# A change to a kernel

A Trainium2 kernel in raw Bass. Each change is traced through the code before it is run; then its result is given, and at the end why.

## The inputs

From the reference program:

~~~python
kernel_name = 'mk_cond_resid_d2_seqx_r2_fb6e60'
~~~

The reference program's inputs, by name, type and shape:

~~~text
x: float32 [8, 512, 512]
cond_1024: float32 [8, 512]
L0_cond_Wx: float32 [512, 2048]
L0_cond_Wh: float32 [512, 2048]
L0_cond_b: float32 [2048]
L1_cond_conv_b: float32 [512]
L1_cond_Wp: float32 [512, 128]
L1_cond_bp: float32 [128]
L1_cond_Ws: float32 [512, 64]
L1_cond_bs: float32 [64]
L1_cond_A_log: float32 [64]
L1_cond_dt_log: float32 [64]
L1_cond_Wo: float32 [64, 512]
L1_cond_bo: float32 [512]
~~~

## The kernel

This version passes the check below. Parts that the changes do not touch are left out, as marked.

~~~python
import concourse.bass as bass
from concourse import mybir
from contextlib import ExitStack
def lstm_ssm_kernel(nc: bass.Bass, x, cond, Wx, Wh, b, conv_b, Wp, bp, Ws, bs, A_log, dt_log, Wo, bo, out):
    f32 = mybir.dt.float32
    f32r = mybir.dt.float32r
    f16 = mybir.dt.float16
    bf16 = mybir.dt.bfloat16
    i32 = mybir.dt.int32
    ALU = mybir.AluOpType
    ACT = mybir.ActivationFunctionType
    NB, T, D, H, G, N = 8, 512, 512, 512, 4, 64
    KC = D // 128
    TB = 32
    NBLK = T // TB
    COLS = NB * TB
    TAPS = 8
    HALO = (TAPS - 1) * NB
    ROW = HALO + COLS
    TT = TB // 2
    NG = T // TT
    TS = 8
    SC = 4096.0
    XR = 4
    HS = 4
    SERIES = 7
    ctx = ExitStack()
    with ctx:
        def sb(name, shape, dt=f32):
            return ctx.enter_context(nc.sbuf_tensor(name, shape, dt))
        def bank(name):
            return ctx.enter_context(nc.psum_tensor(name, [128, 512], f32))
        def sem(name):
            return ctx.enter_context(nc.semaphore(name))
# ... lines 35 to 44 left out
        yt = sb("yt", [128, XR, KC, ROW])
        h32 = sb("h32", [128, KC, HS, NB])
# ... lines 47 to 49 left out
        ot = sb("ot", [128, 2, D])
# ... lines 51 to 54 left out
        woa = sb("woa", [N + 1, D])
# ... lines 56 to 60 left out
        ident = sb("ident", [128, 128])
        diag = sb("diag", [128, 128])
        ones = sb("ones", [128, 128], f32r)
        top = sb("top", [128, 8])
# ... lines 65 to 76 left out
        w2 = sb("w2", [N, COLS])
# ... lines 78 to 80 left out
        ys = sb("ys", [N + 1, 2, COLS])
# ... lines 82 to 84 left out
        scratch = nc.dram_tensor("xw_rows", [2, KC, 128, 512], f32, kind="Internal").ap()
        rec = [bank("recA"), bank("recB")]
        pw = [bank("pw0"), bank("pw1")]
# ... lines 88 to 90 left out
        po = bank("po")
# ... lines 92 to 99 left out
        s_out = [sem(f"s_out{i}") for i in range(2)]
        s_zero, s_ident = sem("s_zero"), sem("s_ident")
        s_os = [sem(f"s_os{q}") for q in range(2)]
        s_h32 = [sem(f"s_h32{q}") for q in range(2)]
        s_rec = [sem(f"s_rec{q}") for q in range(2)]
        s_xtr, s_xmm = sem("s_xtr"), sem("s_xmm")
        s_umm, s_bcmm, s_omm, s_cbmm = sem("s_umm"), sem("s_bcmm"), sem("s_omm"), sem("s_cbmm")
        s_vt, s_st, s_bits, s_top, s_raw = (sem(n) for n in ("s_vt", "s_st", "s_bits", "s_top", "s_raw"))
        s_tr = [sem(f"s_tr{q}") for q in range(2)]
        s_add = [sem(f"s_add{q}") for q in range(2)]
# ... lines 110 to 115 left out
        s_yadd, s_halo, s_wpk, s_cb = sem("s_yadd"), sem("s_halo"), sem("s_wpk"), sem("s_cb")
# ... lines 117 to 120 left out
        s_dtv, s_drive, s_scan, s_ys = sem("s_dtv"), sem("s_drive"), sem("s_scan"), sem("s_ys")
        s_tg = [sem(f"s_tg{q}") for q in range(2)]
        s_tc = [sem(f"s_tc{q}") for q in range(2)]
        s_seed = [sem(f"s_seed{q}") for q in range(2)]
        s_whi, s_whi_d = sem("s_whi"), sem("s_whi_d")
        s_xev, s_wev, s_oev = sem("s_xev"), sem("s_wev"), sem("s_oev")
        s_abs, s_pos, s_ssig, s_ct, s_usb = (sem(n) for n in ("s_abs", "s_pos", "s_ssig", "s_ct", "s_usb"))
        convb_col = lambda c: vecT[:, 16 + c:17 + c]
        cond_col = lambda k, c: vecT[:, 20 + 4 * k + c:21 + 4 * k + c]
# ... lines 130 to 135 left out
        def steps_of(a, m, i):
            return a[:, TB * m + TT * i:TB * m + TT * i + TT, :]
        brow = [xs[z:z + 1, :, :].rearrange("p c n -> p (c n)") for z in (0, 32)]
        def tile_bank(g, c):
            return (pw[0], pw[1], pu, po)[c] if g == 0 else pw[c % 2]
        rawx = [xs[:, :, :].rearrange("p c n -> p (c n)"),
                yt[:, 2:4, :, :].rearrange("p m k r -> p (m k r)")[:, 0:G * H],
                wlo[:, 0:2, :, :].rearrange("p k c f -> p (k c f)").bitcast(f32),
                wlo[:, 2:4, :, :].rearrange("p k c f -> p (k c f)").bitcast(f32)]
        rawm = [r.rearrange("p (g c j u) -> p c j g u", g=G, c=KC, j=4) for r in rawx]
        WX = (2, 0, 3, 1)
        def due(t, first, rate, count):
            return range(max(0, (t - first) * rate), min(count, (t - first + 1) * rate))
        LAST = NBLK - 2
        pieces = [(n, 0, TB) for n in range(NBLK - 1)] + [(NBLK - 1, a, e) for a, e in ((0, 16), (16, 32))]
        NP = len(pieces)
        pieces_of = {n: [i for i, p in enumerate(pieces) if p[0] == n] for n in range(NBLK)}
        MANY = (4, 6, 12)
        EARLY = 8
        def span(i):
            n, a, e = pieces[i]
            return n, a, e, NB * (e - a)
        def conv_order(i):
            n, a, e, cols = span(i)
            if i < NP - 1:
                return [(c, k, a, e) for k in range(TAPS) for c in range(KC)]
            reach = [min(e, e - HS + TAPS - 1 - k) for k in range(TAPS)]
            return ([(c, k, a, reach[k]) for k in range(TAPS) for c in range(KC)] +
                    [(c, k, reach[k], e) for k in range(TAPS) for c in range(KC) if reach[k] < e])
        def rcp_parts(key):
            return 1 if key < 2 or span(key - 2)[3] <= COLS // 2 else 4
        rcp_count = [sum(rcp_parts(f) for f in range(key + 1)) for key in range(NP + 2)]
        def soft_order(key):
            return ["abs", "pos", "sig"], ["den"] + ["rcp"] * rcp_parts(key) + ["w", "w2", "top"] + ["term"] * SERIES + ["sum"]
        def post_order(i):
            on_act, on_dve = soft_order(i + 2)
            return ["u"] + on_act + ["c"] + on_dve + ["drive"] + ["scan"] * NB + ["ys"]
        par_order = sum(soft_order(0), []) + ["dtv"] + sum(soft_order(1), []) + ["dtv", "decay"]
        PAR = (6, 3)
        WPK = (14, 2)
        CB = 24
        def x_base(g):
            return TT * (g - 2) + 1
        def ev_when(g):
            return x_base(g) + KC - 1
        dve_load = [0.0] * (2 * T)
        for t in range(HS - 1, T, HS):
            dve_load[t] += 0.2
        for g in range(2, NG):
            for part in range(2):
                dve_load[ev_when(g) + 2 + part] += 0.34
        DVE_COST = {"den": 0.33, "rcp": 0.46, "w": 0.34, "w2": 0.34, "top": 0.34, "term": 0.44, "sum": 0.44,
                    "drive": 0.44, "scan": 0.2, "ys": 0.35}
        conv_when, post_at, u_when, out_when = {}, {}, {}, {}
        begin = T - TB + 1
        for i, (n, a, e) in enumerate(pieces):
            jobs = len(conv_order(i))
            if i < LAST:
                base = TB * n + TB
                slow = i < LAST - 2
                conv_when[i] = [(0, 6, base + 5, 2), (6, jobs, base + 8, 1)] if slow else [(0, jobs, base + 5, 2)]
                u_when[i] = [base + z for z in ((31, 32, 33, 34) if slow else (19, 20, 21, 22))]
                slot = max(conv_when[i][-1][2] + (jobs - conv_when[i][-1][0] - 1) // conv_when[i][-1][3], u_when[i][-1]) + 1
                room = 0.65 if n < NBLK - 5 else 0.9
                post_at[i] = []
                for name in post_order(i):
                    if name == "den":
                        slot += 1
                    while name in DVE_COST and dve_load[slot] + DVE_COST[name] > room:
                        slot += 1
                    dve_load[slot] += DVE_COST.get(name, 0.0)
                    post_at[i].append(slot)
                out_when[n, 0] = (slot + 1, slot + 2, slot + 3)
                out_when[n, 1] = (slot + 4, slot + 5, slot + 6)
                continue
            many = MANY[i - LAST]
            slot = max(begin + 1, TB * n + e)
            if i == NP - 1:
                conv_when[i] = [(0, KC * TAPS, T - HS, EARLY), (KC * TAPS, jobs, T, jobs)]
                u_when[i] = [T] * KC
                slot = T + 1
            else:
                rate = (3, 5)[i - LAST]
                conv_when[i] = [(0, jobs, slot, rate)]
                u_when[i] = [slot + 1] * KC
                slot += (jobs - 1) // rate + 1
            begin = slot
            post_at[i] = [begin + j // many for j in range(len(post_order(i)))]
            slot = begin + (len(post_order(i)) - 1) // many + 2
            if i == LAST:
                out_when[n, 0] = (slot, slot + 1, slot + 2)
                out_when[n, 1] = (slot + 3, slot + 4, slot + 5)
            elif a < TT <= e:
                out_when[n, 0] = (slot, slot + 1, slot + 1)
        out_when[NBLK - 1, 1] = (T + 1, slot, slot)
        END = slot + 1
        pe_load = [0.0] * (END + 1)
# ... lines 233 to 238 left out
        for when in out_when.values():
# ... lines 240 to 259 left out
        def tiles_done(t):
            return [(g, c) for g, c, k, part in project_at[t] if (k, part) == (KC - 1, 3)]
        block = ctx.enter_context(nc.Block())
        @block.sync
        def _(sync):
            def load_x(g):
                sync.wait_ge(s_xtr, g - 1)
                if g == 2:
                    sync.wait_ge(s_bits, 2)
                sync.dma_start(xn[:, g % 2, :], steps_of(x, g // 2, g % 2)).then_inc(s_xn[g % 2], 16)
            def rows_out(g, c):
                sync.wait_ge(s_wev, KC * g + c + 1)
                if c == 0 and g >= 2:
                    for z in range(2):
                        sync.wait_ge(s_seedin[z], 256 * (g - 1))
                sync.dma_start(scratch[g % 2, c, :, :], xs[:, c, :]).then_inc(s_rows[c], 16)
            def rows_back(g, c, z):
                if c == 0:
                    if 2 * g + z >= 2:
                        sync.wait_ge(s_seed[1], TS * (2 * g + z - 1))
                    else:
                        sync.wait_ge(s_whi, z + 1)
                        sync.wait_ge(s_wlo, z + 1)
                sync.wait_ge(s_rows[c], 16 * (g + 1))
                back = scratch[g % 2, c, :, :].rearrange("(t q) (j f) -> j q t f", q=2 * NB, j=4)
                for j in range(4):
                    sync.dma_start(seed[32 * j:32 * j + 2 * NB, z, :, c // 2, 128 * (c % 2):128 * (c % 2) + 128],
                                   back[j, :, TS // 2 * z:TS // 2 * z + TS // 2, :]).then_inc(s_seedin[z], 16)
# ... lines 288 to 319 left out
            for t in range(END):
# ... lines 321 to 330 left out
                for n in range(NBLK):
                    for i in range(2):
                        if out_when[n, i][2] == t:
                            sync.wait_ge(s_oev, 2 * n + i + 1)
                            sync.dma_start(steps_of(out, n, i).rearrange("b t d -> t b d"),
                                           ot[:, i, :]).then_inc(s_out[i], 16)
            for i in range(2):
                sync.wait_ge(s_out[i], 16 * NBLK)
        @block.gpsimd
        def _(pool):
            pool.memset(ident[:, :], 0.0).then_inc(s_zero, 1)
            pool.wait_ge(s_zero, 1)
            pool.affine_select(out=ident[:, :], in_=ident[:, :], compare_op=ALU.not_equal, fill=1.0, base=0,
# ... lines 344 to 350 left out
            for t in range(T):
                pool.wait_ge(s_tg[0], t + 1)
                pool.tensor_scalar(osc[0][:, :], act[0][:, 2, :], 1.0, SC, ALU.add, ALU.mult).then_inc(s_os[0], 1)
                for q in range(2):
                    pool.wait_ge(s_tc[q], t + 1)
# ... lines 356 to 362 left out
        def _(pe):
            def x_transpose(g, k):
                if k == 0:
                    pe.wait_ge(s_xn[g % 2], 16 * (g // 2 + 1))
                    if g:
                        pe.wait_ge(s_xev, g)
                ins = pe.transpose(px[:, 128 * k:128 * k + 128], xn[:, g % 2, 128 * k:128 * k + 128], ident[:, :])
                if k == KC - 1:
                    ins.then_inc(s_xtr, 1)
# ... lines 372 to 387 left out
            def first_project():
                pe.wait_ge(s_smT, 1)
                pe.wait_ge(s_xev, 1)
                for at, k in enumerate(WX):
# ... lines 392 to 394 left out
                    for c in range(KC):
                        ins = pe.matmul(tile_bank(0, c)[:, :], yt[:, 0, k, HALO:HALO + 128], rawm[k][:, c, :, :, :],
                                        start=(at == 0), stop=False)
                        if c == KC - 1:
                            ins.then_inc(s_raw, 1)
                        if at == KC - 1:
                            x_project(0, c, k, 3)
            def recur(t, half, k):
                if half == 0 and k % 2 == 0:
                    pe.wait_ge(s_h[k // 2], t + 1)
                if k == 0:
                    pe.wait_ge(s_seed[half], t + 1)
                for h in (h0b if t == 0 else [hb[(t - 1) % 2]]):
                    for w in (whi, wlo):
# ... lines 409 to 413 left out
                if k == KC - 1:
                    ins.then_inc(s_rec[half], 1)
            def y_u(i, k):
                n, a, e, cols = span(i)
                if k == 0:
                    pe.wait_ge(s_yadd, (TB * n + e - 1) // HS + 1)
                    if i:
                        pe.wait_ge(s_usb, i)
                    else:
                        pe.wait_ge(s_wev, KC)
                for z in range(2):
                    some = slice(z * cols // 2, z * cols // 2 + cols // 2)
                    src = yt[:, n % XR, k, HALO + NB * a:HALO + NB * e]
                    ins = pe.matmul(pu[N * z:N * z + N, some], ws[:, k, :], src[:, some],
                                    start=(k == 0), stop=(k == KC - 1))
                if k == KC - 1:
                    ins.then_inc(s_umm, 1)
            def conv_bias():
                pe.wait_ge(s_late, 16 * 6)
                pe.wait_ge(s_vecT, 1)
                for c in range(KC):
                    ins = pe.matmul(pbc[:, 0:1], wp[:, c, :], convb_col(c), start=(c == 0), stop=(c == KC - 1))
                ins.then_inc(s_cbmm, 1)
            def conv(i, j):
                n, a, e, cols = span(i)
                order = conv_order(i)
                c, k, lo, hi = order[j]
                if j == 0:
                    if i == 0:
                        pe.wait_ge(s_cb, 2)
                        pe.wait_ge(s_wpk, TAPS * KC)
                    else:
                        pe.wait_ge(s_ct, i)
                    pe.wait_ge(s_halo, n + 1)
                last = hi - 1 + k - (TAPS - 1)
                if last >= 0:
                    pe.wait_ge(s_yadd, (TB * n + last) // HS + 1)
                ins = pe.matmul(pbc[:, NB * (lo - a):NB * (hi - a)], wpk[:, k, c, :],
                                yt[:, n % XR, c, NB * (lo + k):NB * (hi + k)],
                                start=(j == 0), stop=(j == len(order) - 1), skip_group_check=True)
                if j == len(order) - 1:
                    ins.then_inc(s_bcmm, 1)
            def o_residual(n, i, c):
                if c == 0:
                    pe.wait_ge(s_yadd, (TB * n + TT * i + TT - 1) // HS + 1)
                    if (n, i) != (0, 0):
                        pe.wait_ge(s_oev, 2 * n + i)
                    else:
                        pe.wait_ge(s_wev, KC)
                pe.matmul(po[:, 128 * c:128 * c + 128], yt[:, n % XR, c, HALO + 128 * i:HALO + 128 * i + 128],
                          ident[:, :], start=(c == 0), stop=False, is_transpose=True)
            def o_matmul(n, i, z):
                if z == 0:
                    pe.wait_ge(s_ys, 1 + max(p for p in pieces_of[n] if pieces[p][1] < TT * i + TT))
                half = slice(D // 2 * z, D // 2 * z + D // 2)
                ins = pe.matmul(po[:, half], ys[:, n % 2, 128 * i:128 * i + 128], woa[:, half],
                                start=False, stop=(z == 1))
                if z == 1:
                    ins.then_inc(s_omm, 1)
            def beside(t):
                for i in range(NP):
                    for k in range(KC):
                        if u_when[i][k] == t:
                            y_u(i, k)
                    for lo, hi, first, rate in conv_when[i]:
                        for j in due(t, first, rate, hi - lo):
                            conv(i, lo + j)
                for n in range(NBLK):
                    for i in range(2):
                        if out_when[n, i][0] == t:
                            for c in range(KC):
                                o_residual(n, i, c)
                        for z in range(2):
                            if out_when[n, i][1 + z] == t:
                                o_matmul(n, i, z)
                for g in range(2, NG):
                    for k in range(KC):
                        if x_base(g) + k == t:
                            x_transpose(g, k)
                for g, c, k, part in project_at[t]:
                    x_project(g, c, k, part)
# ... lines 495 to 525 left out
        def _(act_eng):
# ... lines 527 to 545 left out
            def x_rows(g, c):
                act_eng.wait_ge(s_xmm, KC * g + c + 1)
                if g == 0 and c == 0:
                    act_eng.wait_ge(s_wxl, 2)
                if g:
                    act_eng.wait_ge(s_rows[c], 16 * g)
                dst = xs[:, c, :].rearrange("p (j g u) -> p j g u", j=4, g=G)
                src = tile_bank(g, c)[:, :].rearrange("p (j g u) -> p j g u", j=4, g=G)
                act_eng.activation(dst[:, :, 0:3, :], src[:, :, 0:3, :], ACT.Copy)
                act_eng.activation(dst[:, :, 3, :], src[:, :, 3, :], ACT.Copy, scale=2.0).then_inc(s_wev, 1)
            def seeds(t, q):
                if t % TS == 0 and q == 0:
                    act_eng.wait_ge(s_seedin[t // TS % 2], 256 * (t // TT + 1))
                act_eng.activation(rec[q][:, 0:256], seed[:, t // TS % 2, t % TS // 2, q, :],
                                   ACT.Copy, scale=mask[:, t % 2:t % 2 + 1]).then_inc(s_seed[q], 1)
            def soft(key, name, src, bias, cols):
                if name == "abs":
                    act_eng.activation(av[:, 0:cols], src, ACT.Abs, bias=bias).then_inc(s_abs, 1)
                elif name == "pos":
                    act_eng.activation(sp[:, 0:cols], src, ACT.Relu, bias=bias).then_inc(s_pos, 1)
                elif name == "sig":
                    act_eng.wait_ge(s_abs, key + 1)
                    act_eng.activation(sg[:, 0:cols], av[:, 0:cols], ACT.Sigmoid, scale=-1.0).then_inc(s_ssig, 1)
            def post(i, name):
                n, a, e, cols = span(i)
                half = cols // 2
                if name == "u":
                    act_eng.wait_ge(s_umm, i + 1)
                    if i:
                        act_eng.wait_ge(s_scan, i)
                    else:
                        act_eng.wait_ge(s_dtv, 2)
                        act_eng.wait_ge(s_late, 16 * 6)
                    act_eng.activation(us[:, 0:half], pu[0:N, 0:half], ACT.Identity, bias=smT[:, 2:3])
                    act_eng.activation(us[:, half:cols], pu[N:2 * N, half:cols], ACT.Identity,
                                       bias=smC[N:2 * N, 1:2]).then_inc(s_usb, 1)
                elif name == "c":
                    if i:
                        act_eng.wait_ge(s_ys, i)
                    act_eng.activation(ct[:, 0:cols], pbc[N:2 * N, 0:cols], ACT.Tanh,
                                       bias=smC[N:2 * N, 0:1]).then_inc(s_ct, 1)
                else:
                    if name == "abs":
                        act_eng.wait_ge(s_bcmm, i + 1)
                    soft(i + 2, name, pbc[0:N, 0:cols], smT[:, 0:1], cols)
            def param(j):
                key = 0 if j < par_order.index("dtv") else 1
                col = (4, 3)[key]
                if par_order[j] == "abs":
                    if key:
                        act_eng.wait_ge(s_dtv, 1)
                    else:
                        act_eng.wait_ge(s_smT, 1)
                soft(key, par_order[j], smT[:, col:col + 1], 0.0, 1)
            def o_store(n, i):
                act_eng.wait_ge(s_omm, 2 * n + i + 1)
                if n:
                    act_eng.wait_ge(s_out[i], 16 * n)
                act_eng.activation(ot[:, i, :], po[:, :], ACT.Copy).then_inc(s_oev, 1)
            def beside(t):
                for i in range(NP):
                    order = post_order(i)
                    for j in range(len(order)):
                        if post_at[i][j] == t:
                            post(i, order[j])
                for j in due(t, *PAR, len(par_order)):
                    param(j)
                for n in range(NBLK):
                    for i in range(2):
                        if out_when[n, i][2] == t:
                            o_store(n, i)
                for g in range(2, NG):
                    for part in range(2):
                        if ev_when(g) + part == t:
                            x_evacuate(g, part)
                for g, c in tiles_done(t):
                    x_rows(g, c)
            def gates(t, q):
                act_eng.wait_ge(s_add[q], t + 1)
                act_eng.activation(act[q][:, 0:G, :].rearrange("p g n -> p (g n)"),
                                   pre[q][:, :, :, :].rearrange("p g c b -> p (g c b)"), ACT.Tanh, scale=gain).then_inc(s_tg[q], 1)
            def opened(t):
                act_eng.wait_ge(s_tg[1], t + 1)
                act_eng.activation(osc[1][:, :], act[1][:, 2, :], ACT.Copy, bias=SC, scale=SC).then_inc(s_os[1], 1)
            def tanh_c(t, q):
                act_eng.wait_ge(s_c[q], t + 2)
                act_eng.activation(tc[q][:, :], act[q][:, 4, :], ACT.Tanh, scale=0.5).then_inc(s_tc[q], 1)
            def wx_high(k):
                act_eng.wait_ge(s_wx[k], 16)
                act_eng.activation(wxh[:, k, :], rawx[k], ACT.Copy).then_inc(s_wxh, 1)
            def wh_high(k):
                dst = whi[:, k, :, :].rearrange("p c (g u) -> p g c u", g=G)
                src = wst[k].rearrange("p (g c u) -> p g c u", g=G, u=32)
                act_eng.activation(dst[:, 0:3, :, :], src[:, 0:3, :, :], ACT.Copy, scale=scale[:, 0:1])
                act_eng.activation(dst[:, 3, :, :], src[:, 3, :, :], ACT.Copy, scale=top[:, 7:8]).then_inc(s_whi, 1)
# ... lines 641 to 677 left out
        def _(dve):
            def x_low(g, part):
                m, i = g // 2, g % 2
                if part == 0:
                    dve.wait_ge(s_xev, g + 1)
                    if g >= 2:
                        dve.wait_ge(s_xmm, KC * (g - 1))
                ks = slice(2 * part, 2 * part + 2)
                ins = dve.tensor_tensor(xl[:, g % 2, ks, :], yt[:, m % XR, ks, HALO + 128 * i:HALO + 128 * i + 128],
                                        xh[:, g % 2, ks, :].bitcast(f32), ALU.subtract)
                if part:
                    ins.then_inc(s_xlow, 1)
            def wx_low(k):
                dve.wait_ge(s_wxh, WX.index(k) + 1)
                dve.tensor_tensor(wxl[:, k, :], rawx[k], wxh[:, k, :].bitcast(f32), ALU.subtract).then_inc(s_wxl, 1)
            SCALES = ((slice(0, 3), scale[:, 0:1]), (slice(3, 4), top[:, 7:8]))
            def wh_high(k):
                for some, by in SCALES:
                    ins = dve.tensor_scalar(whi[:, k, :, :].rearrange("p c (g u) -> p g c u", g=G)[:, some, :, :],
                                            wst[k].rearrange("p (g c u) -> p g c u", g=G, u=32)[:, some, :, :],
                                            by, None, ALU.mult)
                ins.then_inc(s_whi_d, 1)
# ... lines 700 to 717 left out
            def open_(t, q):
                dve.wait_ge(s_rec[q], t + 1)
                dve.transpose(tr[q][:, :, :, :, :].rearrange("p c g z b -> p (c g z b)"),
                              rec[q][:, 0:256]).then_inc(s_tr[q], 1)
            def add(t, q):
                dve.wait_ge(s_tr[q], t + 1)
                dve.tensor_tensor(pre[q][:, :, :, :].rearrange("p g c b -> p c g b"), tr[q][:, :, :, 0, :],
                                  tr[q][:, :, :, 1, :], ALU.add).then_inc(s_add[q], 1)
            def product(t, q):
                dve.wait_ge(s_tg[q], t + 1)
                dve.scalar_tensor_tensor(prod[q][:, :, :], act[q][:, 0:2, :], 1.0, act[q][:, 3:5, :],
                                         ALU.add, ALU.mult).then_inc(s_prod[q], 1)
            def cell(t, q):
                dve.wait_ge(s_prod[q], t + 1)
                dve.scalar_tensor_tensor(act[q][:, 4, :], prod[q][:, 1, :], 0.5, prod[q][:, 0, :],
                                         ALU.mult, ALU.add).then_inc(s_c[q], 1)
            def high(t, q):
                dve.wait_ge(s_tc[q], t + 1)
                dve.wait_ge(s_os[q], t + 1)
                dve.tensor_tensor(hb[t % 2][:, 2 * q:2 * q + 2, 0:NB], osc[q][:, :].rearrange("p (c b) -> p c b", c=2),
                                  tc[q][:, :].rearrange("p (c b) -> p c b", c=2), ALU.mult).then_inc(s_hh[q], 1)
            def low(t, q):
                dve.wait_ge(s_h32[q], t + 1)
                dve.wait_ge(s_hh[q], t + 1)
                dve.tensor_tensor(hb[t % 2][:, 2 * q:2 * q + 2, NB:2 * NB], h32[:, 2 * q:2 * q + 2, t % HS, :],
                                  hb[t % 2][:, 2 * q:2 * q + 2, 0:NB], ALU.subtract).then_inc(s_h[q], 1)
            def output(t):
                n = t // TB
                if t == HS - 1:
                    dve.wait_ge(s_raw, KC)
                if t % TB == HS - 1:
                    dve.wait_ge(s_xlow, 2 * n + 1)
                at = HALO + NB * (t % TB - HS + 1)
                y = yt[:, n % XR, :, at:at + HS * NB]
                dve.scalar_tensor_tensor(y, h32[:, :, :, :].rearrange("p k s b -> p k (s b)"), 0.5 / SC, y,
                                         ALU.mult, ALU.add).then_inc(s_yadd, 1)
            def y_halo(n):
                if n == 0:
                    dve.memset(yt[:, 0, :, 0:HALO], 0.0).then_inc(s_halo, 1)
                    return
                dve.wait_ge(s_yadd, TB * n // HS)
                dve.tensor_copy(yt[:, n % XR, :, 0:HALO], yt[:, (n - 1) % XR, :, COLS:ROW]).then_inc(s_halo, 1)
            def scaled(j):
                k, c = j // KC, j % KC
                if j == 0:
                    dve.wait_ge(s_late, 16 * 6)
                dve.tensor_scalar(wpk[:, k, c, :], wp[:, c, :], cond_col(k, c), None, ALU.mult).then_inc(s_wpk, 1)
            def bias_sum():
                dve.wait_ge(s_cbmm, 1)
                dve.tensor_tensor(smT[:, 0:1], smT[:, 0:1], pbc[0:N, 0:1], ALU.add).then_inc(s_cb, 1)
                dve.tensor_tensor(smC[N:2 * N, 0:1], smC[N:2 * N, 0:1], pbc[N:2 * N, 0:1], ALU.add).then_inc(s_cb, 1)
            def soft(key, name, z, cols):
                S = lambda a: a[:, 0:cols]
                if name == "den":
                    dve.wait_ge(s_ssig, key + 1)
                    dve.tensor_scalar(S(av), S(sg), -1.0, 2.0, ALU.mult, ALU.add).then_inc(s_den, 1)
                elif name == "rcp":
                    some = slice(z * cols // rcp_parts(key), (z + 1) * cols // rcp_parts(key))
                    dve.wait_ge(s_den, key + 1)
                    dve.reciprocal(acc[:, some], av[:, some]).then_inc(s_rcp, 1)
                elif name == "w":
                    dve.wait_ge(s_rcp, rcp_count[key])
                    dve.tensor_tensor(S(sg), S(sg), S(acc), ALU.mult).then_inc(s_w, 1)
                elif name == "w2":
                    dve.wait_ge(s_w, key + 1)
                    dve.tensor_tensor(S(w2), S(sg), S(sg), ALU.mult).then_inc(s_w2, 1)
                elif name == "top":
                    dve.wait_ge(s_w2, key + 1)
                    dve.tensor_scalar(S(acc), S(w2), 1.0 / (2 * SERIES + 1), None, ALU.mult).then_inc(s_ser, 1)
                elif name == "term":
                    i = SERIES - 1 - z
                    dve.wait_ge(s_ser, (SERIES + 1) * key + 1 + z)
                    dve.scalar_tensor_tensor(S(acc), S(acc), 1.0 / (2 * i + 1), S(w2) if i else S(sg),
                                             ALU.add, ALU.mult).then_inc(s_ser, 1)
                elif name == "sum":
                    dve.wait_ge(s_ser, (SERIES + 1) * (key + 1))
                    dve.wait_ge(s_pos, key + 1)
                    dve.scalar_tensor_tensor(S(sp), S(acc), 2.0, S(sp), ALU.mult, ALU.add).then_inc(s_sp, 1)
            def post(i, name, z):
                n, a, e, cols = span(i)
                if name == "drive":
                    dve.wait_ge(s_sp, i + 3)
                    dve.wait_ge(s_usb, i + 1)
                    dve.scalar_tensor_tensor(sp[:, 0:cols], sp[:, 0:cols], dtv[:, 0:1], us[:, 0:cols],
                                             ALU.mult, ALU.mult).then_inc(s_drive, 1)
                elif name == "scan":
                    if z == 0:
                        dve.wait_ge(s_drive, i + 1)
                    init = 0.0
                    if i:
                        before = pieces[i - 1][2] - pieces[i - 1][1]
                        init = st[:, (i - 1) % 2, before - 1, z:z + 1]
                    ins = dve.tensor_tensor_scan(st[:, i % 2, 0:e - a, z], dec[:, 0:e - a], sp[:, z:cols:NB], init,
                                                 ALU.mult, ALU.add)
                    if z == NB - 1:
                        ins.then_inc(s_scan, 1)
                elif name == "ys":
                    dve.wait_ge(s_scan, i + 1)
                    dve.wait_ge(s_ct, i + 1)
                    if n >= 2:
                        dve.wait_ge(s_omm, 2 * (n - 2) + 2)
                    dve.tensor_tensor(ys[0:N, n % 2, NB * a:NB * e], ct[:, 0:cols],
                                      st[:, i % 2, 0:e - a, :].rearrange("p t b -> p (t b)"),
                                      ALU.mult).then_inc(s_ys, 1)
                else:
                    soft(i + 2, name, z, cols)
            def param(j):
                key = 0 if j <= par_order.index("dtv") else 1
                name = par_order[j]
                if name == "dtv":
                    dve.wait_ge(s_sp, key + 1)
                    dve.tensor_copy(dtv[:, key:key + 1], sp[:, 0:1]).then_inc(s_dtv, 1)
                elif name == "decay":
                    dve.wait_ge(s_dtv, 2)
                    dve.tensor_tensor(decay[:, :], dtv[:, 0:1], dtv[:, 1:2], ALU.mult).then_inc(s_dec, 1)
                    dve.wait_ge(s_dec, 2)
                    dve.tensor_scalar(decay[:, :], decay[:, :], -1.0, 1.0, ALU.mult, ALU.add).then_inc(s_dec, 1)
                    dve.wait_ge(s_dec, 3)
                    dve.tensor_scalar(dec[:, :], dec[:, :], decay[:, 0:1], None, ALU.mult).then_inc(s_dec, 1)
                else:
                    z = par_order[:j].count(name) - key * (SERIES if name == "term" else 1)
                    soft(key, name, z, 1)
            def beside(t):
                if (t + 1) % TB == 0 and t + 1 < T:
                    y_halo((t + 1) // TB)
                for i in range(NP):
                    order = post_order(i)
                    for j in range(len(order)):
                        if post_at[i][j] == t:
                            post(i, order[j], order[:j].count(order[j]))
                for g in range(2, NG):
                    for part in range(2):
                        if ev_when(g) + 2 + part == t:
                            x_low(g, part)
                for j in due(t, *PAR, len(par_order)):
                    param(j)
                for j in due(t, *WPK, TAPS * KC):
                    scaled(j)
                if t == CB + 1:
                    bias_sum()
            dve.memset(ys[N:N + 1, :, :], 1.0).then_inc(s_ones, 1)
            dve.memset(dec[:, :], 1.0).then_inc(s_dec, 1)
            for q in range(2):
                dve.memset(act[q][:, 4, :], 0.0).then_inc(s_c[q], 1)
# ... lines 862 to 865 left out
            dve.tensor_reduce(diag[:, 0:16], ident[:, :].rearrange("p (q b) -> p q b", b=NB),
                              mybir.AxisListType.X, ALU.max).then_inc(s_mask, 1)
            dve.wait_ge(s_mask, 1)
            for z in range(2):
                dve.tensor_reduce(mask[:, z:z + 1], diag[:, z:16:4], mybir.AxisListType.X, ALU.max).then_inc(s_mask, 1)
            def largest(k):
                dve.wait_ge(s_wh[k], 16)
                dve.tensor_reduce(top[:, k:k + 1], wst[k], mybir.AxisListType.X, ALU.max,
                                  apply_absolute_value=True).then_inc(s_max, 1)
            largest(0)
            largest(1)
# ... lines 877 to 931 left out
            for t in range(END):
                if t < T:
# ... lines 934 to 940 left out
                    high(t, 0)
                    cell(t, 1)
                    low(t, 0)
                    high(t, 1)
                    low(t, 1)
                    if (t + 1) % HS == 0:
                        output(t)
                beside(t)
_INS = ['x', 'cond_1024', 'L0_cond_Wx', 'L0_cond_Wh', 'L0_cond_b', 'L1_cond_conv_b', 'L1_cond_Wp', 'L1_cond_bp',
        'L1_cond_Ws', 'L1_cond_bs', 'L1_cond_A_log', 'L1_cond_dt_log', 'L1_cond_Wo', 'L1_cond_bo']
_OUTS = [((8, 512, 512), 'float32')]
def kernel(**inputs):
# ... lines 953 to 958 left out
    for name in _INS:
        a = _np.ascontiguousarray(inputs[name])
        arrays[f"in_{name}_dram"] = a
        args.append(nc.dram_tensor(f"in_{name}_dram", a.shape, _mybir.dt.from_np(a.dtype), kind="ExternalInput").ap())
    for i, (shape, dtype) in enumerate(_OUTS):
        dt = _mybir.dt.from_np(_np.dtype(dtype))
        args.append(nc.dram_tensor(f"out_{i}_dram", shape, dt, kind="ExternalOutput").ap())
# ... lines 966 to 970 left out
~~~

## The check

Each version is built for the chip and then run in the instruction-level simulator with its race detector on. The run must end, and the outputs must be finite and agree with the reference within bounds. A version can fail by a data race, a semaphore race, a deadlock, NaN or inf, wrong values, a read of memory that it has not written, or a refusal by the build. The simulator fills memory that was never written with NaN and refuses most reads of bytes that still belong to an earlier tile.

## Change 1, to the kernel above

~~~diff
--- before.py
+++ after.py
@@ -103,7 +103,7 @@
         s_h32 = [sem(f"s_h32{q}") for q in range(2)]
         s_rec = [sem(f"s_rec{q}") for q in range(2)]
         s_xtr, s_xmm = sem("s_xtr"), sem("s_xmm")
-        s_umm, s_bcmm, s_omm, s_cbmm = sem("s_umm"), sem("s_bcmm"), sem("s_omm"), sem("s_cbmm")
+        s_umm, s_bcmm, s_omm, s_omm0, s_cbmm = (sem(n) for n in ("s_umm", "s_bcmm", "s_omm", "s_omm0", "s_cbmm"))
         s_vt, s_st, s_bits, s_top, s_raw = (sem(n) for n in ("s_vt", "s_st", "s_bits", "s_top", "s_raw"))
         s_tr = [sem(f"s_tr{q}") for q in range(2)]
         s_add = [sem(f"s_add{q}") for q in range(2)]
@@ -123,7 +123,7 @@
         s_tc = [sem(f"s_tc{q}") for q in range(2)]
         s_seed = [sem(f"s_seed{q}") for q in range(2)]
         s_whi, s_whi_d = sem("s_whi"), sem("s_whi_d")
-        s_xev, s_wev, s_oev = sem("s_xev"), sem("s_wev"), sem("s_oev")
+        s_xev, s_wev, s_oev, s_oev_d = sem("s_xev"), sem("s_wev"), sem("s_oev"), sem("s_oev_d")
         s_abs, s_pos, s_ssig, s_ct, s_usb = (sem(n) for n in ("s_abs", "s_pos", "s_ssig", "s_ct", "s_usb"))
         convb_col = lambda c: vecT[:, 16 + c:17 + c]
         cond_col = lambda k, c: vecT[:, 20 + 4 * k + c:21 + 4 * k + c]
@@ -138,6 +138,10 @@
         brow = [xs[z:z + 1, :, :].rearrange("p c n -> p (c n)") for z in (0, 32)]
         def tile_bank(g, c):
             return (pw[0], pw[1], pu, po)[c] if g == 0 else pw[c % 2]
+        def out_cols(n, i, z):
+            if (n, i) == (NBLK - 1, 1):
+                return (po, pw[0])[z][:, 0:D // 2]
+            return po[:, D // 2 * z:D // 2 * z + D // 2]
         rawx = [xs[:, :, :].rearrange("p c n -> p (c n)"),
                 yt[:, 2:4, :, :].rearrange("p m k r -> p (m k r)")[:, 0:G * H],
                 wlo[:, 0:2, :, :].rearrange("p k c f -> p (k c f)").bitcast(f32),
@@ -150,8 +154,9 @@
         pieces = [(n, 0, TB) for n in range(NBLK - 1)] + [(NBLK - 1, a, e) for a, e in ((0, 16), (16, 32))]
         NP = len(pieces)
         pieces_of = {n: [i for i, p in enumerate(pieces) if p[0] == n] for n in range(NBLK)}
-        MANY = (4, 6, 12)
         EARLY = 8
+        def adds(step):
+            return step // HS + 1 + (step == T - 1)
         def span(i):
             n, a, e = pieces[i]
             return n, a, e, NB * (e - a)
@@ -159,17 +164,20 @@
             n, a, e, cols = span(i)
             if i < NP - 1:
                 return [(c, k, a, e) for k in range(TAPS) for c in range(KC)]
-            reach = [min(e, e - HS + TAPS - 1 - k) for k in range(TAPS)]
-            return ([(c, k, a, reach[k]) for k in range(TAPS) for c in range(KC)] +
-                    [(c, k, reach[k], e) for k in range(TAPS) for c in range(KC) if reach[k] < e])
+            reach = [[a] * TAPS] + [[min(e, known + TAPS - k) for k in range(TAPS)] for known in (e - HS - 1, e - 2, e - 1)]
+            return [(c, k, reach[z][k], reach[z + 1][k]) for z in range(3) for k in range(TAPS) for c in range(KC)
+                    if reach[z][k] < reach[z + 1][k]]
         def rcp_parts(key):
-            return 1 if key < 2 or span(key - 2)[3] <= COLS // 2 else 4
+            if key < 2 or key == NP + 1:
+                return 1
+            return span(key - 2)[3] * 4 // COLS
         rcp_count = [sum(rcp_parts(f) for f in range(key + 1)) for key in range(NP + 2)]
         def soft_order(key):
-            return ["abs", "pos", "sig"], ["den"] + ["rcp"] * rcp_parts(key) + ["w", "w2", "top"] + ["term"] * SERIES + ["sum"]
+            return ["abs", "sig", "pos"], ["den"] + ["rcp"] * rcp_parts(key) + ["w", "w2", "top"] + ["term"] * SERIES + ["sum"]
         def post_order(i):
             on_act, on_dve = soft_order(i + 2)
-            return ["u"] + on_act + ["c"] + on_dve + ["drive"] + ["scan"] * NB + ["ys"]
+            on_act = ["u"] + on_act if i < NP - 1 else on_act + ["u"]
+            return on_act + ["c"] + on_dve + ["drive"] + ["scan"] * NB + ["ys"]
         par_order = sum(soft_order(0), []) + ["dtv"] + sum(soft_order(1), []) + ["dtv", "decay"]
         PAR = (6, 3)
         WPK = (14, 2)
@@ -195,38 +203,36 @@
                 slow = i < LAST - 2
                 conv_when[i] = [(0, 6, base + 5, 2), (6, jobs, base + 8, 1)] if slow else [(0, jobs, base + 5, 2)]
                 u_when[i] = [base + z for z in ((31, 32, 33, 34) if slow else (19, 20, 21, 22))]
-                slot = max(conv_when[i][-1][2] + (jobs - conv_when[i][-1][0] - 1) // conv_when[i][-1][3], u_when[i][-1]) + 1
                 room = 0.65 if n < NBLK - 5 else 0.9
-                post_at[i] = []
-                for name in post_order(i):
-                    if name == "den":
-                        slot += 1
-                    while name in DVE_COST and dve_load[slot] + DVE_COST[name] > room:
-                        slot += 1
-                    dve_load[slot] += DVE_COST.get(name, 0.0)
-                    post_at[i].append(slot)
+            elif i < NP - 1:
+                rate = (3, 5)[i - LAST]
+                conv_when[i] = [(0, jobs, max(begin, TB * n + e) + 1, rate)]
+                u_when[i] = [max(begin, TB * n + e) + 2] * KC
+                room = 1.0
+            else:
+                conv_when[i] = [(0, KC * TAPS, T - HS, EARLY), (KC * TAPS, jobs - KC, T - 1, jobs), (jobs - KC, jobs, T, KC)]
+                u_when[i] = [T + 1] * KC
+                post_at[i] = [T + 1] * len(post_order(i))
+                continue
+            slot = max(conv_when[i][-1][2] + (jobs - conv_when[i][-1][0] - 1) // conv_when[i][-1][3], u_when[i][-1]) + 1
+            if i == NP - 2:
+                slot = max(slot, post_at[i - 1][-1] + 1)
+            part = 0.3 + 0.7 * (e - a) / TB
+            post_at[i] = []
+            for name in post_order(i):
+                if name in ("sig", "den"):
+                    slot += 1
+                while name in DVE_COST and dve_load[slot] + part * DVE_COST[name] > room:
+                    slot += 1
+                dve_load[slot] += part * DVE_COST.get(name, 0.0)
+                post_at[i].append(slot)
+            if i <= LAST:
                 out_when[n, 0] = (slot + 1, slot + 2, slot + 3)
                 out_when[n, 1] = (slot + 4, slot + 5, slot + 6)
-                continue
-            many = MANY[i - LAST]
-            slot = max(begin + 1, TB * n + e)
-            if i == NP - 1:
-                conv_when[i] = [(0, KC * TAPS, T - HS, EARLY), (KC * TAPS, jobs, T, jobs)]
-                u_when[i] = [T] * KC
-                slot = T + 1
             else:
-                rate = (3, 5)[i - LAST]
-                conv_when[i] = [(0, jobs, slot, rate)]
-                u_when[i] = [slot + 1] * KC
-                slot += (jobs - 1) // rate + 1
+                out_when[n, 0] = (slot + 1, slot + 2, slot + 3)
             begin = slot
-            post_at[i] = [begin + j // many for j in range(len(post_order(i)))]
-            slot = begin + (len(post_order(i)) - 1) // many + 2
-            if i == LAST:
-                out_when[n, 0] = (slot, slot + 1, slot + 2)
-                out_when[n, 1] = (slot + 3, slot + 4, slot + 5)
-            elif a < TT <= e:
-                out_when[n, 0] = (slot, slot + 1, slot + 1)
+        slot = max(T + 2, max(max(when) for when in out_when.values()) + 1)
         out_when[NBLK - 1, 1] = (T + 1, slot, slot)
         END = slot + 1
         pe_load = [0.0] * (END + 1)
@@ -331,6 +337,8 @@
                 for n in range(NBLK):
                     for i in range(2):
                         if out_when[n, i][2] == t:
+                            if (n, i) == (NBLK - 1, 1):
+                                sync.wait_ge(s_oev_d, 1)
                             sync.wait_ge(s_oev, 2 * n + i + 1)
                             sync.dma_start(steps_of(out, n, i).rearrange("b t d -> t b d"),
                                            ot[:, i, :]).then_inc(s_out[i], 16)
@@ -416,7 +424,7 @@
             def y_u(i, k):
                 n, a, e, cols = span(i)
                 if k == 0:
-                    pe.wait_ge(s_yadd, (TB * n + e - 1) // HS + 1)
+                    pe.wait_ge(s_yadd, adds(TB * n + e - 1))
                     if i:
                         pe.wait_ge(s_usb, i)
                     else:
@@ -447,7 +455,7 @@
                     pe.wait_ge(s_halo, n + 1)
                 last = hi - 1 + k - (TAPS - 1)
                 if last >= 0:
-                    pe.wait_ge(s_yadd, (TB * n + last) // HS + 1)
+                    pe.wait_ge(s_yadd, adds(TB * n + last))
                 ins = pe.matmul(pbc[:, NB * (lo - a):NB * (hi - a)], wpk[:, k, c, :],
                                 yt[:, n % XR, c, NB * (lo + k):NB * (hi + k)],
                                 start=(j == 0), stop=(j == len(order) - 1), skip_group_check=True)
@@ -455,21 +463,26 @@
                     ins.then_inc(s_bcmm, 1)
             def o_residual(n, i, c):
                 if c == 0:
-                    pe.wait_ge(s_yadd, (TB * n + TT * i + TT - 1) // HS + 1)
+                    pe.wait_ge(s_yadd, adds(TB * n + TT * i + TT - 1))
                     if (n, i) != (0, 0):
                         pe.wait_ge(s_oev, 2 * n + i)
                     else:
                         pe.wait_ge(s_wev, KC)
-                pe.matmul(po[:, 128 * c:128 * c + 128], yt[:, n % XR, c, HALO + 128 * i:HALO + 128 * i + 128],
-                          ident[:, :], start=(c == 0), stop=False, is_transpose=True)
+                if (n, i) == (NBLK - 1, 1) and c == 2:
+                    pe.wait_ge(s_wev, KC * NG)
+                pe.matmul(out_cols(n, i, c // 2)[:, 128 * (c % 2):128 * (c % 2) + 128],
+                          yt[:, n % XR, c, HALO + 128 * i:HALO + 128 * i + 128],
+                          ident[:, :], start=(c == 0 or c == 2 and (n, i) == (NBLK - 1, 1)), stop=False, is_transpose=True)
             def o_matmul(n, i, z):
                 if z == 0:
                     pe.wait_ge(s_ys, 1 + max(p for p in pieces_of[n] if pieces[p][1] < TT * i + TT))
                 half = slice(D // 2 * z, D // 2 * z + D // 2)
-                ins = pe.matmul(po[:, half], ys[:, n % 2, 128 * i:128 * i + 128], woa[:, half],
-                                start=False, stop=(z == 1))
+                ins = pe.matmul(out_cols(n, i, z), ys[:, n % 2, 128 * i:128 * i + 128], woa[:, half],
+                                start=False, stop=(z == 1 or (n, i) == (NBLK - 1, 1)))
                 if z == 1:
                     ins.then_inc(s_omm, 1)
+                elif (n, i) == (NBLK - 1, 1):
+                    ins.then_inc(s_omm0, 1)
             def beside(t):
                 for i in range(NP):
                     for k in range(KC):
@@ -569,11 +582,11 @@
             def post(i, name):
                 n, a, e, cols = span(i)
                 half = cols // 2
+                if i and name == post_order(i)[0]:
+                    act_eng.wait_ge(s_scan, i)
                 if name == "u":
                     act_eng.wait_ge(s_umm, i + 1)
-                    if i:
-                        act_eng.wait_ge(s_scan, i)
-                    else:
+                    if i == 0:
                         act_eng.wait_ge(s_dtv, 2)
                         act_eng.wait_ge(s_late, 16 * 6)
                     act_eng.activation(us[:, 0:half], pu[0:N, 0:half], ACT.Identity, bias=smT[:, 2:3])
@@ -598,9 +611,13 @@
                         act_eng.wait_ge(s_smT, 1)
                 soft(key, par_order[j], smT[:, col:col + 1], 0.0, 1)
             def o_store(n, i):
-                act_eng.wait_ge(s_omm, 2 * n + i + 1)
                 if n:
                     act_eng.wait_ge(s_out[i], 16 * n)
+                if (n, i) == (NBLK - 1, 1):
+                    act_eng.wait_ge(s_omm0, 1)
+                    act_eng.activation(ot[:, i, 0:D // 2], out_cols(n, i, 0), ACT.Copy).then_inc(s_oev, 1)
+                    return
+                act_eng.wait_ge(s_omm, 2 * n + i + 1)
                 act_eng.activation(ot[:, i, :], po[:, :], ACT.Copy).then_inc(s_oev, 1)
             def beside(t):
                 for i in range(NP):
@@ -743,6 +760,12 @@
                                   hb[t % 2][:, 2 * q:2 * q + 2, 0:NB], ALU.subtract).then_inc(s_h[q], 1)
             def output(t):
                 n = t // TB
+                if t >= T - 2:
+                    first, some = (T - HS, HS - 1) if t == T - 2 else (T - 1, 1)
+                    y = yt[:, n % XR, :, HALO + NB * (first % TB):HALO + NB * (first % TB + some)]
+                    dve.scalar_tensor_tensor(y, h32[:, :, first % HS:first % HS + some, :].rearrange("p k s b -> p k (s b)"),
+                                             0.5 / SC, y, ALU.mult, ALU.add).then_inc(s_yadd, 1)
+                    return
                 if t == HS - 1:
                     dve.wait_ge(s_raw, KC)
                 if t % TB == HS - 1:
@@ -821,6 +844,10 @@
                                       ALU.mult).then_inc(s_ys, 1)
                 else:
                     soft(i + 2, name, z, cols)
+            def last_columns():
+                dve.wait_ge(s_omm, 2 * NBLK)
+                dve.wait_ge(s_out[1], 16 * (NBLK - 1))
+                dve.tensor_copy(ot[:, 1, D // 2:D], out_cols(NBLK - 1, 1, 1)).then_inc(s_oev_d, 1)
             def param(j):
                 key = 0 if j <= par_order.index("dtv") else 1
                 name = par_order[j]
@@ -855,6 +882,8 @@
                     scaled(j)
                 if t == CB + 1:
                     bias_sum()
+                if t == out_when[NBLK - 1, 1][2]:
+                    last_columns()
             dve.memset(ys[N:N + 1, :, :], 1.0).then_inc(s_ones, 1)
             dve.memset(dec[:, :], 1.0).then_inc(s_dec, 1)
             for q in range(2):
@@ -943,7 +972,7 @@
                     low(t, 0)
                     high(t, 1)
                     low(t, 1)
-                    if (t + 1) % HS == 0:
+                    if (t + 1) % HS == 0 or t == T - 2:
                         output(t)
                 beside(t)
 _INS = ['x', 'cond_1024', 'L0_cond_Wx', 'L0_cond_Wh', 'L0_cond_b', 'L1_cond_conv_b', 'L1_cond_Wp', 'L1_cond_bp',
~~~

### Trace

1. Hunks in order.
- Semaphores `s_omm0` and `s_oev_d` are added. `out_cols` sends the last tile's second half to bank `pw[0]`.
- `MANY` goes. `adds(step)` gives one extra count for step 511.
- `conv_order` of the last piece has three reach stages. `rcp_parts` changes. ACT order becomes abs, sig, pos, and the last piece's "u" follows them.
- The scheduler: pieces 14 and 15 now use the DVE load search, piece 16 is placed at T+1, and `begin = slot` stands after the posting of every piece below 16.
- sync waits on `s_oev_d` for the last store. PE waits use `adds`. `o_residual` and `o_matmul` use `out_cols`.
- ACT: `s_scan` wait on the first op of a piece. `o_store` copies half. DVE: `output` at 510 and 511, and `last_columns`.

2. `s_yadd` counts. Outputs at t = 3, 7, ..., 507 give 127, t=510 gives 128, t=511 gives 129. `adds(507)`=127, `adds(510)`=128, `adds(511)`=129. At 510 `first`=508, `some`=3, h32 slots 0..2, yt columns from HALO+8*28. At 511 it is slot 3, columns HALO+8*31. The `low(t, 1)` wait on `s_h32` precedes both. The counts agree.

3. `conv_order(16)`, a=16, e=32. Stage 0 reach is 32 for k=0..3, then 31, 30, 29, 28: 32 jobs. Stage 1 extends k=4..7 to 32, 32, 32, 31: 16 jobs. Stage 2 is k=7, 31 to 32: 4 jobs. The total is 52. Job 0 has `start` and covers all 128 columns, so later jobs accumulate. The largest `last` per stage is 27, 30, 31, giving waits 127, 128, 129. The order within the bank is sound.

4. Soft order. "sig" waits `s_abs` at key+1 directly after "abs"; "pos" writes `sp`. Could `sp` or `av` still be in use by the previous piece? `if i and name == post_order(i)[0]: act_eng.wait_ge(s_scan, i)` covers "u" for i<16 and "abs" for 16. The scan comes after every reader of `av` and reads `sp` last. For the parameters, `s_dtv` 1 guards key 1. `rcp_count` uses the same `rcp_parts`: 4, then 2 for key 17, 1 for key 18. Closed.

5. Which slots does the scheduler give? The last piece is fixed: `conv_when[16] = [(0, KC * TAPS, T - HS, EARLY), ...`, so PE issues `conv(16, 0)` in `beside(508)`. Its wait is `pe.wait_ge(s_ct, i)`, that is `s_ct` >= 16. `s_ct` rises once per "c"; value 16 needs "c" of piece 15, which needs `conv(15, 31)` first through "abs" and `s_bcmm` 16. So conv of piece 15 must precede t=508 in PE's program. Run the schedule.

6. Piece 13: base=448, conv 453..468 at rate 2, `u_when` 467..470, slot=471, room 0.9, part 1.0. "sig" moves to 472, "den" to 473. Placing: 473 den and rcp, 474 rcp, 475 rcp, 476 rcp and w, 477 w2 and top, 478 two terms, 479 one (0.2 already there), 480 and 481 two each, 482 sum and drive, 483 three scans, 484 four, 485 one scan and ys. So `begin`=485.

7. Piece 14: conv starts at max(485, 480)+1=486 at rate 3, jobs 486..496, slot=497, room 1.0. "sig" 498, "den" 499 with one rcp (0.2+0.33+0.46=0.99), 500 two rcp, 501 rcp and w, 502 w2 and top, 503 one term, 504..506 two each, 507 sum, 508 drive and two scans, 509 five scans, 510 one scan and ys. `begin`=510.

8. Piece 15: conv starts at max(510, 496)+1=511, rate 5, so jobs 511..517; slot=518, so "c" is at 519.
Is this sensitive to rounding? A piece's DVE cost is 0.33+1.84+1.02+3.08+0.88+1.6+0.35=9.1. At room 0.9 from 473 piece 13 cannot end before 483; then conv 14 ends at 494 or later, den is at 497 or later, and 9.1 at room 1.0 ends at 506 or later. Conv 15 then starts at 507 or later and at 5 per slot ends at 513 or later. Even that bound leaves its last job after 508.

9. Consequence. In PE program order `conv(16, 0)` at t=508 precedes every `conv(15, j)`. It waits for `s_ct` 16. "c" of piece 14 at 498 brings the count only to 15. "c" of piece 15 stands on ACT after "abs" with `s_bcmm` >= 16, whose increment is by `conv(15, 31)`, behind the blocked wait on the same PE stream. Nothing else printed increments `s_ct`. Meanwhile the recurrence of t=509 onward cannot issue on PE, so ACT and DVE stop too. The prior placement put piece 15's conv at 496..502 and its "c" at 503, before 508; the new search lost that.

10. Does something fail before t=508? Conv 14 at 486 waits `s_ct` 14, met by piece 13's "c" at 472. `y_u(14)` at 487 waits `s_usb` 14, met by "u" at 471. ACT piece 14 waits `s_scan` 14, set at 485. Out stores of block 13 are at 486..491, after ys at 485. Nothing is blocked or unordered there.

11. Later places, briefly. `last_columns` reads `pw[0]` after `s_omm` 32, and ACT reads `po` after `s_omm0`: separate banks, with `start` set for c=2. The Trainium skill (PSUM) says collisions are per bank and quadrant, so the two reads do not meet. `pw[0]` reuse is held by `s_wev` 128, and sync waits on both halves. `dve_load` has 1024 entries, enough for the new slots. `pe_load` and the projection lines are partly left out and not relied on.

12. Weighing. Step 9 is a fault, and it holds on every schedule: PE waits at t=508 for a semaphore whose producer depends on later PE instructions. The forecast is a hang.

Verdict before the run: it deadlocks (chance of passing: 4 in 100).

### Result

The version deadlocked.

~~~text
DeadlockException: Deadlock detected!
simulate(): machine quiescent with 25 timeline(s) still parked — deadlock:
  core 0 I-1856: parked on SemWait { wait: SyncWait { sync_type: semaphore, id: 194, ant_name: Some("s_oev"), wait_mode: sem_ge_imm, wait_value: Some(29), wait_reg: None }, receive_overhead_ns: 0 }
  core 0 I-44212: parked on SemWait { wait: SyncWait { sync_type: semaphore, id: 199, ant_name: Some("s_ct"), wait_mode: sem_ge_imm, wait_value: Some(16), wait_reg: None }, receive_overhead_ns: 12 }
  core 0 I-51758: parked on SemWait { wait: SyncWait { sync_type: semaphore, id: 144, ant_name: Some("s_add0"), wait_mode: sem_ge_imm, wait_value: Some(510), wait_reg: None }, receive_overhead_ns: 8 }
[cut]
~~~

## Trying a fix

Step 9 found it: the parked `s_ct` wait for 16 is `conv(16, 0)`, and `s_add0` 510 is `gates(509, 0)`. Repair must finish piece 15 by slot 510, before the last tile's `o_residual`; so `begin` moves ahead of posting and `room` becomes 1.5.

~~~diff
--- before.py
+++ after.py
@@ -209,5 +209,5 @@
                 conv_when[i] = [(0, jobs, max(begin, TB * n + e) + 1, rate)]
                 u_when[i] = [max(begin, TB * n + e) + 2] * KC
-                room = 1.0
+                room = 1.5
             else:
                 conv_when[i] = [(0, KC * TAPS, T - HS, EARLY), (KC * TAPS, jobs - KC, T - 1, jobs), (jobs - KC, jobs, T, KC)]
@@ -218,4 +218,5 @@
             if i == NP - 2:
                 slot = max(slot, post_at[i - 1][-1] + 1)
+            begin = slot
             part = 0.3 + 0.7 * (e - a) / TB
             post_at[i] = []
@@ -232,5 +233,4 @@
             else:
                 out_when[n, 0] = (slot + 1, slot + 2, slot + 3)
-            begin = slot
         slot = max(T + 2, max(max(when) for when in out_when.values()) + 1)
         out_when[NBLK - 1, 1] = (T + 1, slot, slot)
~~~

Recounted, piece 14's conv runs 481..491 and its posts end at 501; piece 15's conv runs 497..503, its "c" stands at 505 and its "ys" at 509. Output (15, 0) takes 510..512, before (15, 1) at 513. Moving `begin` alone would end piece 15 at 515, after piece 16's posts. The left-out projection placement and the never-reached tail code remain the risks. Chance of passing: 83 in 100.

The patched version passed the check.

The patched version passed, which bears out the placement of pieces 14 and 15 and lets the tail code after t=508 run; it was not run on a chip. The patch cures the fault. It gives up the 1.0 packing limit, and piece 15's conv now overlaps piece 14's posting. Neither the `begin` move nor `room` was tested alone. The 515 in the try is a miscount: with `begin` moved alone, the "ys" of piece 15 falls in slot 514, which is still after piece 16's posts in slot 513. The left-out projection placement was named only as a risk.

## Why change 1 failed

The deciding rule comes from the code: one engine's stream cannot pass its own wait, so an increment that depends on a later instruction of that stream never comes.

Before the change, the `begin` from which piece 15 was placed was the slot just after piece 14's conv, not after its posting. That kept piece 15's conv and its "c" ahead of the fixed start at `T - HS`.

A chip would hang too; the Trainium skill's page on debugging hangs lists unsatisfiable semaphore waits as a cause.

The trace in hindsight. Steps 5 to 9 decided it, with the right cause; the slots of pieces 13, 14 and 15 and the slack bound in step 8 hold when recounted.

One false statement, harmless: step 10 says "Out stores of block 13 are at 486..491". The stores are at 488 and 491; the other slots hold the residual and output matmuls.

Step 9's claim that the recurrence stops from 509 rested partly on the left-out PE loop, and the failing run fits it. Step 11's later places were not reached in that run. The patched version leaves their code as it was and passes, so the simulator found no fault there.

To carry over. When a change moves the slots of some instructions, work the new slots out to numbers and check that each wait on an engine's stream comes after the instructions of that same stream on which the increments it counts depend, directly or through another engine.
